# A change to a kernel

A Trainium2 kernel in raw Bass. Each change is traced through the code before it is run; then its result is given, and at the end why.

## The inputs

From the reference program:

~~~python
kernel_name = 'mk_decoder_preln_d1_seqx_r8_863f4c'
~~~

The reference program's inputs, by name, type and shape:

~~~text
x: float32 [64, 64, 128]
ctx_1024: float32 [64, 64, 128]
L0_attn_W_in: float32 [256, 128]
L0_attn_b_in: float32 [256]
L0_attn_W_s: float32 [128, 128]
L0_attn_b_s: float32 [128]
L0_attn_W_o: float32 [128, 128]
L0_attn_b_o: float32 [128]
L0_ffn_router_w: float32 [7, 128]
L0_ffn_routing_bias: float32 [7]
L0_ffn_sw1: float32 [352, 128]
L0_ffn_sw2: float32 [128, 352]
L0_ffn_sw3: float32 [352, 128]
L0_ffn_ew1: float32 [7, 352, 128]
L0_ffn_ew2: float32 [7, 128, 352]
L0_ffn_ew3: float32 [7, 352, 128]
~~~

## The kernel

This version passes the check below. Parts that the changes do not touch are left out, as marked.

~~~python
from contextlib import ExitStack
import numpy as np
import concourse.bass as bass
from concourse import mybir
F32 = mybir.dt.float32
F32R = mybir.dt.float32r
BF16 = mybir.dt.bfloat16
I32 = mybir.dt.int32
U32 = mybir.dt.uint32
ALU = mybir.AluOpType
ACT = mybir.ActivationFunctionType
AX_X = mybir.AxisListType.X
P = 128
NSEQ, T, D = 64, 64, 128
TOK = NSEQ * T
NT = TOK // P
CT = 4
NC = NT // CT
CW = CT * P
NE = 7
SH = NE
HID = 352
KC = 3
KW = [128, 128, HID - 256]
NS = (TOK - NE) // P + NE
# ... lines 26 to 29 left out
CAP = TOK + P
TABLE = NE * CAP + (NS - NT) * P
EPS = 1e-5
BIG = 1e30
class Track:
    def __init__(self, sem):
        self.sem, self.n = sem, 0
    def __call__(self, ins, by=1):
        self.n += by
        ins.then_inc(self.sem, by)
        return (self.sem, self.n)
def after(eng, *marks):
    for m in marks:
        if m is not None:
            eng.wait_ge(m[0], m[1])
def program(nc, x, ctx, ctxT, w_gT, w_v, b_in, w_sT, b_s, w_oT, b_o, router, r_bias, w13, w2, out):
    pe, dve, act, pool, sp = nc.tensor, nc.vector, nc.scalar, nc.gpsimd, nc.sync
    stack = ExitStack()
    with stack:
        def sem(name):
            return stack.enter_context(nc.semaphore(name))
        def sb(name, shape, dt=F32, at=stack, side=None):
            return at.enter_context(nc.sbuf_tensor(name, shape, dt, side=side))
        pe_done, dve_done, act_done, pool_done = (Track(sem(n)) for n in ("pe_done", "dve_done", "act_done", "pool_done"))
        bank = [stack.enter_context(nc.psum_tensor(f"bank{i}", [P, 512], F32)) for i in range(8)]
        def load(eng, dst, src, name):
            s = sem(name)
            eng.dma_start(dst, src).then_inc(s, 16)
# ... lines 58 to 60 left out
        dist = nc.dram_tensor("dist", [NSEQ, T, T], F32, kind="Internal").ap()
        routed = nc.dram_tensor("routed", [TABLE, ROW], F32, kind="Internal").ap()
        xr = sb("xr", [P, NT, D])
# ... lines 64 to 66 left out
        minus_r = sb("minus_r", [P, P], F32R)
        w2_sb = sb("w2_sb", [P, NE + 1, KC, D])
        rt = sb("rt", [P, NE + 1])
        ident = sb("ident", [P, P])
        iota_i = sb("iota_i", [P, P], I32)
        iota_f = sb("iota_f", [P, P])
# ... lines 73 to 81 left out
        x_in = [load(sp, xr[:, c * CT:(c + 1) * CT, :], rows(x)[:, c * CT:(c + 1) * CT, :], f"x_in{c}") for c in range(1)]
        cn = sb("cn", [P, NT, D])
        bounds = sb("bounds", [P, 2, NT])
        def fetch_table(func):
            act_done(act.activation(scratch[:, :], ident[0:1, 0:1], func))
            after(act, (act_done.sem, act_done.n))
# ... lines 88 to 90 left out
        m_ident = pool_done(pool.affine_select(out=ident[:, :], in_=ident[:, :], compare_op=ALU.not_equal, fill=1.0,
                                               base=0, pattern=[[-1, P]], channel_multiplier=1))
# ... lines 93 to 117 left out
        Q = NSEQ
# ... lines 119 to 121 left out
        dd = sb("dd", [P, HT2, T], at=early, side="right")
# ... lines 123 to 125 left out
        W = sb("W", [P, HT2 + 1])
        swap = sb("swap", [P, P])
        both = sb("both", [P, Q], BF16)
        crossing = sb("crossing", [P, T])
        mirror = sb("mirror", [P, 4])
        pool_done(pool.memset(R[:, 0, :], BIG))
        pool_done(pool.memset(R[:, 1:, 0:1], BIG))
        pool_done(pool.memset(W[:, 0:1], 1.0))
        after(pool, m_iota)
# ... lines 135 to 141 stand in the diff
            for t in range(CT):
# ... lines 143 to 157 stand in the diff
            w_g = sb("w_g", [P, D], at=st)
            w_val = sb("w_val", [P, D], at=st)
            w_s = sb("w_s", [P, D], at=st)
            w_sv = sb("w_sv", [P, D], at=st)
            w_o = sb("w_o", [P, D], at=st)
            bias = sb("bias", [P, 6], at=st)
            bo = sb("bo", [P, D], at=st)
            bo_hi = sb("bo_hi", [P, D], F32R, at=st)
            bo_lo = sb("bo_lo", [P, D], at=st)
            bo_2 = sb("bo_2", [P, D], F32R, at=st)
            one = sb("one", [P, P], at=st)
            one_r = sb("one_r", [P, P], F32R, at=st)
# ... lines 170 to 175 left out
            halves = sb("halves", [P, 2, P], F32R, at=st)
            normT = sb("normT", [P, 2, P], F32R, at=st)
            xn = sb("xn", [P, 2, CT, D], at=st)
            xnT = sb("xnT", [P, 2, CW], at=st)
            keep = sb("keep", [P, 2, CW], at=st)
            sv = sb("sv", [P, 2, CW], at=st)
            gv = sb("gv", [P, 2, CW], at=st)
            h = sb("h", [P, 2, CW], at=st)
            sn = sb("sn", [P, 2, CT, D], at=st)
            sT = sb("sT", [P, 2, CW], at=st)
            d2 = sb("d2", [P, 2, CT, T], at=early, side="right")
            m_w = [load(act, w_g[:, :], w_gT, "l_wg"), load(act, w_val[:, :], w_v, "l_wv"), load(act, w_s[:, :], w_sT, "l_ws"),
                   load(act, bias[:, 0:2], b_in, "l_bin"), load(act, bias[:, 2:3], b_s, "l_bs"), load(act, w_o[:, :], w_oT, "l_wo")]
            m_bo = load(act, bo[:, :], b_o.rearrange("(a d) -> a d", a=1).broadcast_to([P, D]), "l_bo")
            cn_in, cT_in = {}, {}
            for c in range(1, NC + 4):
                if c < NC:
                    x_in.append(load(sp, xr[:, c * CT:(c + 1) * CT, :], rows(x)[:, c * CT:(c + 1) * CT, :], f"x_in{c}"))
                if 0 <= c - 3 < NC:
                    k = c - 3
                    cn_in[k] = load(sp, cn[:, k * CT:(k + 1) * CT, :], rows(ctx)[:, k * CT:(k + 1) * CT, :], f"cn_in{k}")
                if 0 <= c - 4 < NC:
                    k = c - 4
                    cT_in[k] = load(sp, cT[:, k * CW:(k + 1) * CW], ctxT[:, k * CW:(k + 1) * CW], f"cT_in{k}")
            m_rt = load(sp, rt[:, :], router, "rt_in")
            m_w13 = {e: load(sp, w13_sb[:, e, :] if e < NE else w13_sh[:, :], w13[:, e, :], f"w13_in{e}") for e in range(NE, -1, -1)}
            m_w2 = {e: load(sp, w2_sb[:, e, :, :], w2[:, e, :, :], f"w2_in{e}") for e in range(NE, -1, -1)}
            m = pool_done(pool.memset(one[:, :], 1.0))
            after(pool, m)
            m_one = pool_done(pool.affine_select(out=one[:, :], in_=one[:, :], compare_op=ALU.is_ge, fill=0.0,
                                                 base=1, pattern=[[0, P]], channel_multiplier=-1))
            m_sel = pool_done(pool.memset(pick[:, :, :, :], 0.0))
# ... lines 208 to 231 stand in the diff
            dist_rows = dist.rearrange("k i j -> (k i) j").rearrange("(n p) j -> p n j", p=P)
            SC = NSEQ // NC
            def fetch_distances(c):
                sp.wait_ge(s_dist[c % 2], (c // 2 + 1) * 16)
                for u in range(2):
                    sp.dma_start(near[u * Q + c * SC:u * Q + (c + 1) * SC, :, :],
                                 dist[c * SC:(c + 1) * SC, u * HT2:(u + 1) * HT2, :]).then_inc(s_near, 16)
            def old(name, c):
                return hist.get((name, c))
            def mark(name, c, m):
                hist[(name, c)] = m
                return m
            def need(name, c):
                assert c < 0 or (name, c) in hist, (name, c)
                return hist.get((name, c))
# ... lines 247 to 262 stand in the diff
                after(pool, m_xn)
                mark("xadd", c, pool_done(pool.tensor_tensor(xr[:, s, :], xr[:, s, :], xn[:, b, :, :], ALU.add)))
                after(act, m_t, need("SVp", c - 2))
                mark("xnT", c, act_done(act.copy(xnT[:, b, :], X_T[:, :])))
            def gates_of(c):
                b = c % 2
                after(pe, need("xnT", c), m_w[0], need("keep", c - 1))
                mark("Zp", c, pe_done(pe.matmul(Z[:, :], w_g[:, :], xnT[:, b, :], start=True, stop=True)))
                after(pe, m_fold, need("tanh", c - 1))
# ... lines 272 to 278 stand in the diff
            def squares(c):
                b = c % 2
                after(act, cn_in[c], need("sq", c - 2))
# ... lines 282 to 316 stand in the diff
                    after(pool, m)
                    mark("shift1", c, pool_done(pool.tensor_scalar(shift1[:, b, :], shift1[:, b, :], -1.0, None, ALU.mult)))
                m = pool_done(pool.tensor_tensor(norms[:, c, 0, :], rstds[:, 1, s], rstds[:, 1, s], ALU.mult))
                after(pool, m)
                m = pool_done(pool.tensor_scalar(norms[:, c, 0, :], norms[:, c, 0, :], -D * EPS, float(D), ALU.mult, ALU.add))
                parts = halves[:, b, 0:64].rearrange("p (a k) -> p a k", a=2)
                after(pool, m, need("sq", c), m_halves, need("normt", c - 2))
                m = pool_done(pool.tensor_copy(parts[:, :, 0:CT], norms[:, c, :, :]))
                after(pool, m)
# ... lines 326 to 332 stand in the diff
                if own < CT:
                    after(act, need("shift1", c), need("sTt", c - 2))
                    for t in range(own, CT):
                        n = c * CT + t
                        mark("sn", c, act_done(act.activation(sn[:, b, t, :], xr[:, n, :], ACT.Identity, bias=shift1[:, b, t:t + 1], scale=rstds[:, 1, n:n + 1])))
            def state_turned(c):
                b = c % 2
                after(pe, need("sn_dve", c), need("sn", c) if c < NC - 2 else None, need("sT", c - 1))
# ... lines 341 to 347 stand in the diff
                after(act, m_nt)
# ... lines 349 to 356 stand in the diff
                    pe_done(pe.matmul(o[:, a], cT[:, c * CW + t * P:c * CW + (t + 1) * P], sT[:, b, a], start=True, stop=False, skip_group_check=True))
                    pe_done(pe.matmul(o[:, a], pick_r[:, 0, t, :], normT[:, b, :], start=False, stop=False, skip_group_check=True))
                    mark(("ABt", t), c, pe_done(pe.matmul(o[:, a], normT[:, b, :], pick_r[:, 1, t, :], start=False, stop=True, skip_group_check=True)))
                mark("ABp", c, need(("ABt", CT - 1), c))
            def evict(c):
                b = c % 2
                after(act, need("ABp", c))
                if c >= 2:
                    act.wait_ge(s_dist[b], c // 2 * 16)
# ... lines 366 to 423 stand in the diff
                m_sel = pool_done(pool.affine_select(out=side, in_=side, compare_op=ALU.not_equal, fill=1.0,
# ... lines 425 to 477 stand in the diff
            state_turned(c + 1)
            product(c)
            evict(c)
            product(c + 1)
            evict_last()
            m_dist = [(s_near, ((NC - 1) * 2 + SC) * 16)]
            stage1_end = [(t.sem, t.n) for t in (pe_done, dve_done, act_done, pool_done)]
        m1 = pool_done(pool.iota(prio_i[:, :], [[-1, NE]], base=NE, channel_multiplier=0))
        m2 = pool_done(pool.iota(i128_i[:, :], [[P, NT]], base=0, channel_multiplier=0))
        after(pool, m1)
        pool_done(pool.tensor_copy(prio[:, :], prio_i[:, :]))
        after(pool, m2)
# ... lines 490 to 494 left out
        m1 = pool_done(pool.memset(tri[:, :], 1.0))
        m2 = pool_done(pool.memset(restart[:, :, :], 1.0))
# ... lines 497 to 501 left out
        pool_done(pool.affine_select(out=tri[:, :], in_=tri[:, :], compare_op=ALU.is_gt, fill=0.0,
                                     base=0, pattern=[[1, P]], channel_multiplier=-1))
# ... lines 504 to 530 left out
            after(pool, m)
            m = pool_done(pool.memset(mirror[a * HT2:(a + 1) * HT2, 3:4], (2 * T if a == 3 else T) - 0.5))
        m_mirror = m
        after(pool, m_mirror)
# ... lines 535 to 540 stand in the diff
            nl = sb("nl", [P, HT2, T], BF16, at=st)
            yu = sb("yu", [P, HT2, T], BF16, at=st)
            gate2 = sb("gate2", [P, HT2, T + 1], BF16, at=st)
# ... lines 544 to 563 left out
            ahead = [a[0:Q, :, :].rearrange("q i j -> q (i j)") for a in (dd, near)]
            back = [a[Q:P, :, :].rearrange("q i j -> q (i j)") for a in (dd, near)]
            for r in blocks:
                a = slice(r.start * T, r.stop * T)
                act_done(act.activation(ahead[0][:, a], ahead[1][:, a], ACT.Sqrt))
                m_dd.append(act_done(act.activation(back[0][:, a], back[1][:, ::-1][:, a], ACT.Sqrt)))
            after(sp, m_tri, m_dd[-1])
            m_rb = load(sp, rb[:, :], r_bias.rearrange("(a e) -> a e", a=1).broadcast_to([P, NE]), "l_rb")
            spare = routed[NE * CAP:, :].rearrange("(k p) r -> p k r", p=P)
            m_spare = load(sp, spare, fill[:, None, :].to_broadcast([P, NS - NT, ROW]), "spare_out")
            row_dd = [next((m_dd[k] for k, r in enumerate(blocks) if r.start == i), None) for i in range(HT2)]
            def keep_busy(count):
                for _ in range(count):
                    pe_done(pe.matmul(bank[5][:, :], warm[:, 0:P], warm[:, :], start=True, stop=True))
# ... lines 578 to 601 stand in the diff
                m_gate[k] = act_done(act.mul(gate2[:, r, 1:], nl[:, r, :], 2.0 * T))
            def stops(k):
                r = ROWS[k]
                n = r.stop - r.start
                after(dve, m_up[r.stop - 1])
                m_stop[k] = dve_done(dve.tensor_tensor(stop[:, r, 1:], yu[:, r, :], even[:, None, :].to_broadcast([P, n, T]), ALU.add))
# ... lines 608 to 658 left out
            m_total = dve_done(dve.tensor_tensor(total[:, :], last[:, 1:], meet[:, :], ALU.add))
# ... lines 660 to 663 left out
            m_slot = dve_done(dve.scalar_tensor_tensor(slot[:, :], total[:, :], least[:, :], crossing[:, :], ALU.is_le, ALU.mult))
# ... lines 665 to 667 left out
            m = dve_done(dve.tensor_scalar(W[:, HT2:HT2 + 1], best[:, :], mirror[:, 0:1], mirror[:, 1:2], ALU.mult, ALU.add))
            after(dve, m_dF[len(ROWS) - 1])
            for i in range(HT2 - 1, 0, -1):
# ... lines 671 to 676 stand in the diff
            after(dve, m, m_wd)
            for k in range(2):
                dve_done(dve.tensor_copy(Wd[0:Q, k, :, 0:HT2], W[0:Q, None, k:k + HT2].to_broadcast([Q, 2, HT2])))
            for k in range(2):
                turned = W[Q:P, ::-1][:, k:k + HT2]
                m = dve_done(dve.tensor_copy(Wd[Q:P, k, :, HT2:T], turned[:, None, :].to_broadcast([Q, 2, HT2])))
            after(pe, m)
            for k in range(2):
                m = pe_done(pe.matmul(WT[:, k * Q:(k + 1) * Q], Wd[:, k, :, :].rearrange("q a i -> q (a i)"), both[:, :], start=True, stop=True))
# ... lines 686 to 692 left out
            stage2_end = [m_paths] + [(t.sem, t.n) for t in (dve_done, act_done, pool_done)]
# ... lines 694 to 710 left out
        ekc, skc = (room.take(NS, NE, parts=1) for _ in range(2))
        ekf, ekr, started_at = (room.take(NS, parts=1) for _ in range(3))
# ... lines 713 to 716 left out
        middle = sb("middle", [P, NT])
        reach = sb("reach", [P, NT])
        shift = sb("shift", [P, NT])
# ... lines 720 to 725 stand in the diff
        fetch_table(ACT.Silu)
        for e in (pe, dve, act, pool, sp):
            after(e, *stage2_end)
        m_id = pool_done(pool.iota(pay[:, :, ROW - 1:].bitcast(I32), [[P, NT], [1, 1]], base=0, channel_multiplier=1))
        ALIGN, X_T, RING, Y, ROUTE = bank[0], bank[2], (bank[3], bank[4], bank[5], bank[1]), bank[6], bank[7]
# ... lines 731 to 733 left out
        m = dve_done(dve.tensor_tensor(middle[:, :], bounds[:, 0, :], bounds[:, 1, :], ALU.add))
        m2 = dve_done(dve.tensor_tensor(reach[:, :], bounds[:, 1, :], bounds[:, 0, :], ALU.subtract))
        after(dve, m)
        m_mid = dve_done(dve.tensor_scalar(middle[:, :], middle[:, :], -0.5, None, ALU.mult))
# ... lines 738 to 740 left out
        def distance_to_middle(c):
            after(act, m_mid, m_iota, old("al", c - 2))
            for t in range(CT):
                mark(("abs", t), c, act_done(act.activation(mk[:, c % 2, t, :], iota_f[:, :], ACT.Abs,
                                                            bias=middle[:, c * CT + t:c * CT + t + 1])))
# ... lines 746 to 768 left out
        def normed(c):
            if c < OWN:
                dve.wait_ge(*old("rstd", c))
# ... lines 772 to 780 left out
        def turned(c):
# ... lines 782 to 785 left out
        def keep_turned(c):
            act.wait_ge(*old("turned", c))
# ... lines 788 to 905 left out
        def store_x3(c):
            after(sp, old("x3", c))
            sp.dma_start(rows(out)[:, c * CT:(c + 1) * CT, :], xr[:, c * CT:(c + 1) * CT, :]).then_inc(s_x3, 16)
        def shared():
            last, m_y = None, None
            for c in range(NC):
# ... lines 912 to 923 left out
                m_mid = multiply(c, 1, *last)
                if c >= 2:
                    finish_x3(c - 1, m_y)
# ... lines 927 to 946 stand in the diff
            for t in range(CT):
                r = slice(t * P, (t + 1) * P)
                for k in range(KC - 1):
                    pe.matmul(o[t][:, 0:D], h[0:KW[k], c % 2, k, r], w2_sb[0:KW[k], SH, k, :], start=(k == 0), stop=False, skip_group_check=True)
            after(pe, old("assigned", 0)[1])
            turn_x(0)
            high_x(0)
            low_x(0)
            after(pe, m_h)
            k, order = KC - 1, (3, 2, 0, 1)
            for t in order:
                r = slice(t * P, (t + 1) * P)
# ... lines 959 to 1066 left out
            next(assign, None)
        for _ in expert:
            pass
        m_end, m_rows, m_ek = old("assigned", 0)
# ... lines 1071 to 1077 stand in the diff
            for c in range(4):
                store_x3(c)
            after(sp, m_end)
            sp.load(fill_reg, fill_at[0:1, 0:NE])
            for e in range(NE):
                base = sp.snap(fill_reg[e], min_val=e * CAP, max_val=e * CAP + TOK)
                sp.dma_start(routed[bass.ds(base, P), :], fill[:, :]).then_inc(s_end[e], 16)
            for c in range(4, NC - 2):
                store_x3(c)
            sp.wait_ge(s_put, NT * 16)
            after(sp, m_rows, m_spare, *((s_end[e], 16) for e in range(NE)))
            for s in range(NS):
# ... lines 1090 to 1093 left out
                if s >= XB:
                    sp.wait_ge(s_o[(s - XB) % 4], ((s - XB) // 4 + 1) * 16)
                base = sp.snap(row_reg[s % 4], min_val=0, max_val=TABLE - P)
                sp.dma_start(xs[:, s % XB, :], routed[bass.ds(base, P), :]).then_inc(s_xi[s % XB], 16)
        def pe_tiles():
            up_reg = [pe.alloc_register(f"up_expert{k}") for k in range(4)]
            down_reg = [pe.alloc_register(f"down_expert{k}") for k in range(4)]
            pe.load(up_reg, up_at[0:1, 0:4])
            for s in range(NS + 2):
                i, j, k = s % 2, (s + 1) % 2, s % 4
                if s < NS:
                    base = pe.snap(up_reg[k], min_val=0, max_val=(NE - 1) * 2 * HID)
                    pe.wait_ge(s_xT, s + 1)
                    if s >= 2:
                        pe.wait_ge(s_h, s - 1)
                    left = xs_hi[:, i, :], xs_lo[:, i, :]
                    if s == 1:
                        pe.wait_ge(*old("x3", NC - 1))
                    three(A[i][:, 0:HID], left, (hi_flat[:, bass.ds(base, HID)], lo_flat[:, bass.ds(base, HID)])).then_inc(s_a, 1)
                    if s == 0:
                        pe.wait_ge(*old(("x3", 3), NC - 1))
                    three(U[i][:, 0:HID], left, (hi_flat[:, bass.ds(base + HID, HID)], lo_flat[:, bass.ds(base + HID, HID)])).then_inc(s_u, 1)
                if k == 0:
# ... lines 1117 to 1142 stand in the diff
                if s < NS:
                    act.wait_ge(s_a, s + 1)
# ... lines 1145 to 1177 stand in the diff
                pool.wait_ge(s_ys, s + 1)
                pool.indirect_dma_start(out_rows, bass.IndirectOffsetOnAxis(ap=xs[:, s % XB, ROW - 1:ROW].bitcast(U32), axis=0),
                                        y[:, s % 4, :], None, bounds_check=TOK - 1, oob_is_err=False,
# ... lines 1181 to 1186 stand in the diff
        dve_tiles()
        pool_tiles()
        after(sp, *((s_o[k], 16 * len(range(k, NS, 4))) for k in range(4)))
_OUTS = [((64, 64, 128), "float32")]
def kernel(**inputs):
# ... lines 1192 to 1213 left out
    for name, a in args_np.items():
        a = _np.ascontiguousarray(a)
        arrays[f"in_{name}"] = a
        args.append(nc.dram_tensor(f"in_{name}", a.shape, _mybir.dt.from_np(a.dtype), kind="ExternalInput").ap())
    args.append(nc.dram_tensor("out_0", (64, 64, 128), _mybir.dt.float32, kind="ExternalOutput").ap())
# ... lines 1219 to 1221 left out
~~~

## The check

Each version is built for the chip and then run in the instruction-level simulator with its race detector on. The run must end, and the outputs must be finite and agree with the reference within bounds. A version can fail by a data race, a semaphore race, a deadlock, NaN or inf, wrong values, a read of memory that it has not written, or a refusal by the build. The simulator fills memory that was never written with NaN and refuses most reads of bytes that still belong to an earlier tile.

## Change 1, to the kernel above

~~~diff
--- before.py
+++ after.py
@@ -135,7 +135,7 @@
         pool_done(pool.tensor_scalar(even[:, :], iota_f[:, 0:T], 2.0, None, ALU.mult))
         m_early = pool_done(pool.tensor_scalar(odd[:, :], iota_f[:, 0:T], 2.0, 1.0, ALU.mult, ALU.add))
         bn_read = []
-        def moments(k, c, src_ready):
+        def ln_stats(k, c, src_ready):
             g = len(bn_read) % BNR
             after(dve, src_ready, bn_read[-BNR] if len(bn_read) >= BNR else None)
             marks = [dve_done(dve.bn_stats(bn[:, g, t, :], xr[:, c * CT + t, :])) for t in range(CT)]
@@ -143,15 +143,11 @@
                 after(dve, marks[t])
                 m = dve_done(dve.bn_aggr(mvs[:, k, c * CT + t, :], bn[:, g, t, :]))
             bn_read.append(m)
-            return m
-        def rstd_of(k, c, m):
             s = slice(c * CT, (c + 1) * CT)
             after(dve, m)
             m = dve_done(dve.tensor_scalar(ve[:, k, s], mvs[:, k, s, 1], EPS, None, ALU.add))
             after(pool, m, m_half)
             return pool_done(pool.tensor_tensor(rstds[:, k, s], ve[:, k, s], half[:, s], ALU.pow))
-        def ln_stats(k, c, src_ready):
-            return rstd_of(k, c, moments(k, c, src_ready))
         def normalise(k, n, dst):
             return dve_done(dve.tensor_scalar(dst, xr[:, n, :], mvs[:, k, n, 0:1], rstds[:, k, n:n + 1], ALU.subtract, ALU.mult))
         with ExitStack() as st:
@@ -208,24 +204,21 @@
             X_T, Z, SV, OUT, S_T, NORM, AB = bank[0:7]
             after(act, m_ident)
             fetch_table(ACT.Sigmoid)
+            after(act, m_w[3], m_w[4])
+            act_done(act.mul(bias[:, 3:4], bias[:, 0:1], -1.0))
+            m_nb = act_done(act.mul(bias[:, 4:5], bias[:, 2:3], -1.0))
             def keep_warm(count):
                 for _ in range(count):
                     pe_done(pe.matmul(bank[7][:, :], warm[:, 0:P], warm[:, :], start=True, stop=True))
             after(pe, m_warm)
-            keep_warm(14)
+            keep_warm(8)
             after(pe, m_w[1], m_w[2])
-            m_wsv = pe_done(pe.matmul(OUT[:, 0:D], w_val[:, :], w_s[:, :], start=True, stop=True))
+            pe_done(pe.matmul(OUT[:, 0:D], w_val[:, :], w_s[:, :], start=True, stop=True))
             after(pe, m_w[3])
-            m_bin = pe_done(pe.matmul(NORM[:, 0:1], w_s[:, :], bias[:, 1:2], start=True, stop=True))
-            keep_warm(2)
-            after(act, m_wsv)
-            m_fold = act_done(act.copy(w_sv[:, :], OUT[:, 0:D]))
-            def fold_biases():
-                after(act, m_w[3], m_w[4])
-                act_done(act.mul(bias[:, 3:4], bias[:, 0:1], -1.0))
-                m_nb = act_done(act.mul(bias[:, 4:5], bias[:, 2:3], -1.0))
-                after(act, m_bin, m_nb)
-                return act_done(act.activation(bias[:, 5:6], NORM[:, 0:1], ACT.Identity, bias=bias[:, 4:5], scale=-1.0))
+            m = pe_done(pe.matmul(NORM[:, 0:1], w_s[:, :], bias[:, 1:2], start=True, stop=True))
+            after(act, m, m_nb)
+            act_done(act.copy(w_sv[:, :], OUT[:, 0:D]))
+            m_fold = act_done(act.activation(bias[:, 5:6], NORM[:, 0:1], ACT.Identity, bias=bias[:, 4:5], scale=-1.0))
             hist = {}
             s_dist = [sem("dist_even"), sem("dist_odd")]
             s_near = sem("near_in")
@@ -247,16 +240,12 @@
             def span(c):
                 return slice(c * CT, (c + 1) * CT)
             def stats_in(c):
-                mark("mom0", c, moments(0, c, x_in[c]))
-            def variance_in(c):
-                mark("rstd", c, rstd_of(0, c, need("mom0", c)))
-            def normed_in(c, ahead=None):
+                mark("rstd", c, ln_stats(0, c, x_in[c]))
+            def normed_in(c):
                 b, s = c % 2, span(c)
                 after(dve, need("rstd", c), need("xnT", c - 2), need("xadd", c - 2))
                 for t in range(CT):
                     m_xn = normalise(0, c * CT + t, xn[:, b, t, :])
-                    if t == 0 and ahead is not None:
-                        variance_in(ahead)
                 after(pe, m_xn, m_ident, need("xnT", c - 1))
                 for t in range(CT):
                     m_t = pe_done(pe.transpose(X_T[:, t * P:(t + 1) * P], xn[:, b, t, :], ident[:, :]))
@@ -272,7 +261,7 @@
                 mark("SVp", c, pe_done(pe.matmul(SV[:, :], w_sv[:, :], xnT[:, b, :], start=True, stop=True)))
             def squash(c):
                 b = c % 2
-                after(act, need("Zp", c), need("scan", c - 2), m_bias)
+                after(act, need("Zp", c), need("scan", c - 2))
                 mark("keep", c, act_done(act.activation(keep[:, b, :], Z[:, :], ACT.Sigmoid, bias=bias[:, 3:4], scale=-1.0)))
                 after(act, need("SVp", c))
                 mark("tanh", c, act_done(act.activation(sv[:, b, :], SV[:, :], ACT.Tanh, bias=bias[:, 5:6], scale=-1.0)))
@@ -282,35 +271,27 @@
                 for t in range(CT):
                     m = act_done(act.activation(sq[:, b, t, :], cn[:, c * CT + t, :], ACT.Square, accum_out=norms[:, c, 1, t:t + 1]))
                 mark("sq", c, m)
-            def values(c):
+            def scan_states(c):
                 b = c % 2
                 after(dve, need("keep", c), need("tanh", c))
-                mark("gv", c, dve_done(dve.scalar_tensor_tensor(gv[:, b, :], keep[:, b, :], 1.0, sv[:, b, :], ALU.subtract, ALU.mult)))
-            def scan_states(c):
-                b = c % 2
-                after(dve, need("gv", c))
+                m = dve_done(dve.scalar_tensor_tensor(gv[:, b, :], keep[:, b, :], 1.0, sv[:, b, :], ALU.subtract, ALU.mult))
+                after(dve, m)
                 m = dve_done(dve.memset(keep[:, b, 0:CW:T], 0.0))
                 after(dve, m, need("OUTp", c - 2))
                 mark("scan", c, dve_done(dve.tensor_tensor_scan(h[:, b, :], keep[:, b, :], gv[:, b, :], 0.0, ALU.mult, ALU.add)))
             def project(c):
                 b = c % 2
-                o = OUT if c < NC - 1 else SV
-                after(pe, m_bo2, need("x1", c - 1) if c < NC - 1 else need("tanh", c))
-                pe_done(pe.matmul(o[:, :], one_r[:, :], bo_2[:, None, :].to_broadcast([P, CT, D]), start=True, stop=False, skip_group_check=True))
+                after(pe, m_bo2, need("x1", c - 1))
+                pe_done(pe.matmul(OUT[:, :], one_r[:, :], bo_2[:, None, :].to_broadcast([P, CT, D]), start=True, stop=False, skip_group_check=True))
                 after(pe, need("scan", c), m_w[5])
                 for t in range(CT):
-                    m = pe_done(pe.matmul(o[:, t * D:(t + 1) * D], h[:, b, t * P:(t + 1) * P], w_o[:, :], start=False, stop=True, skip_group_check=True))
+                    m = pe_done(pe.matmul(OUT[:, t * D:(t + 1) * D], h[:, b, t * P:(t + 1) * P], w_o[:, :], start=False, stop=True, skip_group_check=True))
                 mark("OUTp", c, m)
             def joined(c):
-                s = span(c)
-                o = OUT if c < NC - 1 else SV
+                b, s = c % 2, span(c)
                 after(dve, need("OUTp", c), need("xadd", c))
-                mark("x1", c, dve_done(dve.tensor_tensor(xr[:, s, :], o[:, :].rearrange("p (t d) -> p t d", d=D), xr[:, s, :], ALU.add)))
-            def state_stats(c):
-                mark("mom1", c, moments(1, c, need("x1", c)))
-            def state_rows(c):
-                b, s = c % 2, span(c)
-                m_r2 = mark("rstd1", c, rstd_of(1, c, need("mom1", c)))
+                m_x1 = mark("x1", c, dve_done(dve.tensor_tensor(xr[:, s, :], OUT[:, :].rearrange("p (t d) -> p t d", d=D), xr[:, s, :], ALU.add)))
+                m_r2 = mark("rstd1", c, ln_stats(1, c, m_x1))
                 after(pool, m_r2, need("sn", c - 2))
                 if c < NC - 2:
                     m = pool_done(pool.tensor_tensor(shift1[:, b, :], mvs[:, 1, s, 0], rstds[:, 1, s], ALU.mult))
@@ -326,7 +307,7 @@
                 mark("halves", c, pool_done(pool.tensor_tensor(parts[:, :, CT:2 * CT], norms[:, c, :, :], parts[:, :, 0:CT].bitcast(F32), ALU.subtract)))
             def state_normed(c):
                 b = c % 2
-                own = 1 if c < NC - 2 else CT
+                own = 2 if c < NC - 2 else CT
                 after(dve, need("rstd1", c), need("sTt", c - 2))
                 for t in range(own):
                     mark("sn_dve", c, normalise(1, c * CT + t, sn[:, b, t, :]))
@@ -341,7 +322,7 @@
                 for t in range(CT):
                     m = pe_done(pe.transpose(S_T[:, t * P:(t + 1) * P], sn[:, b, t, :], ident[:, :]))
                 m_t = mark("sTt", c, m)
-                after(pe, need("halves", c), need("normT", c - 1), m_bias)
+                after(pe, need("halves", c), need("normT", c - 1), m_fold)
                 m_nt = mark("normt", c, pe_done(pe.transpose(NORM[:, 0:P], halves[:, b, :].bitcast(F32), ident[:, :])))
                 after(act, m_t, need("ABp", c - 2))
                 mark("sT", c, act_done(act.mul(sT[:, b, :], S_T[:, :], -2.0)))
@@ -349,8 +330,7 @@
                 mark("normT", c, act_done(act.copy(normT[:, b, :], NORM[:, 0:P])))
             def product(c):
                 b = c % 2
-                after(pe, need("sT", c), need("normT", c), m_pick, cT_in[c])
-                after(pe, *((need("d2", c - 1),) if c < NC - 1 else (need("xnT", c), need("keep", c))))
+                after(pe, need("sT", c), need("normT", c), m_pick, cT_in[c], need("d2", c - 1))
                 for t in range(CT):
                     a = slice(t * P, (t + 1) * P)
                     o = AB if c < NC - 1 else (X_T, Z)[t // 2]
@@ -366,58 +346,41 @@
                 for q in range(2):
                     r = slice(q * T, (q + 1) * T)
                     m = mark("d2", c, act_done(act.activation(d2[r, b, :, :], AB[r, :].rearrange("p (t j) -> p t j", t=CT)[:, :, r], ACT.Relu)))
+                after(sp, m)
+                sp.dma_start(dist_rows[:, c * CT:(c + 1) * CT, :], d2[:, b, :, :]).then_inc(s_dist[b], 16)
                 if c:
                     fetch_distances(c - 1)
-                after(sp, m)
-                sp.dma_start(dist_rows[:, c * CT:(c + 1) * CT, :], d2[:, b, :, :]).then_inc(s_dist[b], 16)
             def evict_last():
                 c, b = NC - 1, (NC - 1) % 2
-                for eng in (act, dve):
-                    eng.wait_ge(s_dist[b], c // 2 * 16)
+                act.wait_ge(s_dist[b], c // 2 * 16)
                 for part in range(2):
-                    eng, o = (act, dve)[part], (X_T, Z)[part]
                     two = slice(2 * part, 2 * part + 2)
-                    after(eng, need(("ABt", 2 * part + 1), c))
-                    done = []
+                    after(act, need(("ABt", 2 * part + 1), c))
+                    o = (X_T, Z)[part]
                     for q in range(2):
                         r = slice(q * T, (q + 1) * T)
-                        left = o[r, :].rearrange("p (t j) -> p t j", t=CT)[:, two, r]
-                        if part:
-                            done.append(dve_done(dve.tensor_scalar(d2[r, b, two, :], left, 0.0, None, ALU.max)))
-                        else:
-                            done.append(act_done(act.activation(d2[r, b, two, :], left, ACT.Relu)))
-                    for q in range(2):
-                        r = slice(q * T, (q + 1) * T)
+                        m = act_done(act.activation(d2[r, b, two, :], o[r, :].rearrange("p (t j) -> p t j", t=CT)[:, two, r], ACT.Relu))
                         queue = act if q else sp
-                        after(queue, done[q])
+                        if q == 0 and part:
+                            fetch_distances(c - 1)
+                        after(queue, m)
                         for t in range(2 * part, 2 * part + 2):
                             k = 2 * (c * CT + t) + q
                             queue.dma_start(near[k:P:Q, :, :], d2[r, b, t, :]).then_inc(s_near, 16)
-                fetch_distances(c - 1)
             stats_in(0)
-            variance_in(0)
             stats_in(1)
-            normed_in(0, 1)
-            keep_warm(2)
-            m_bias = fold_biases()
+            normed_in(0)
+            gates_of(0)
+            squash(0)
+            stats_in(2)
+            normed_in(1)
             after(act, m_one, m_bo)
             act_done(act.copy(one_r[:, :], one[:, :]))
             m_bohi = act_done(act.copy(bo_hi[:, :], bo[:, :]))
-            gates_of(0)
-            squash(0)
-            stats_in(2)
-            normed_in(1, 2)
-            squares(0)
             gates_of(1)
             squash(1)
-            after(dve, m_bohi, m_ident)
-            m = dve_done(dve.tensor_tensor(bo_lo[:, :], bo[:, :], bo_hi[:, :].bitcast(F32), ALU.subtract))
-            after(dve, m)
-            m = dve_done(dve.tensor_scalar(bo_lo[:, :], bo_lo[:, :], ident[:, 1:2], None, ALU.mult))
-            after(dve, m)
-            m_bo2 = dve_done(dve.scalar_tensor_tensor(bo_2[:, :], bo_hi[:, :].bitcast(F32), ident[:, 0:1], bo_lo[:, :], ALU.mult, ALU.add))
             stats_in(3)
-            normed_in(2, 3)
+            normed_in(2)
             for base in (0, 4, 32, 36):
                 side = pick[:, base // 32, :, :]
                 after(pool, m_sel)
@@ -425,53 +388,53 @@
                                                  base=-base, pattern=[[-1, CT], [0, P]], channel_multiplier=1))
             m_pick = m_sel
             m_halves = pool_done(pool.memset(halves[:, :, :].bitcast(F32), 0.0))
+            after(dve, m_bohi, m_ident)
+            m = dve_done(dve.tensor_tensor(bo_lo[:, :], bo[:, :], bo_hi[:, :].bitcast(F32), ALU.subtract))
+            after(dve, m)
+            m = dve_done(dve.tensor_scalar(bo_lo[:, :], bo_lo[:, :], ident[:, 1:2], None, ALU.mult))
+            after(dve, m)
+            m_bo2 = dve_done(dve.scalar_tensor_tensor(bo_2[:, :], bo_hi[:, :].bitcast(F32), ident[:, 0:1], bo_lo[:, :], ALU.mult, ALU.add))
+            squares(0)
             squares(1)
             for c in range(NC - 2):
-                values(c)
-                if c:
-                    state_rows(c - 1)
+                if c < NC - 3:
+                    gates_of(c + 2)
+                if c >= 2:
+                    evict(c - 2)
                 scan_states(c)
                 project(c)
-                gates_of(c + 2)
+                if c == NC - 3:
+                    gates_of(c + 2)
                 squares(c + 2)
-                if c >= 2:
-                    evict(c - 2)
-                if c + 4 < NC:
-                    stats_in(c + 4)
                 if c:
                     state_normed(c - 1)
                 squash(c + 2)
                 if c == 0:
                     after(act, m_pick)
                     m_pick = act_done(act.copy(pick_r[:, :, :, :], pick[:, :, :, :]))
-                else:
+                if c:
                     state_turned(c - 1)
+                if c + 4 < NC:
+                    stats_in(c + 4)
                 if c + 3 < NC:
-                    normed_in(c + 3, c + 4 if c + 4 < NC else None)
+                    normed_in(c + 3)
                 if c:
                     product(c - 1)
                 joined(c)
-                state_stats(c)
             c = NC - 2
-            values(c)
-            state_rows(c - 1)
+            evict(c - 2)
             scan_states(c)
             project(c)
-            evict(c - 2)
             state_normed(c - 1)
             state_turned(c - 1)
-            values(c + 1)
+            keep_warm(4)
+            scan_states(c + 1)
             joined(c)
-            scan_states(c + 1)
             project(c + 1)
             product(c - 1)
             keep_warm(5)
-            state_stats(c)
-            state_rows(c)
+            evict(c - 1)
             joined(c + 1)
-            evict(c - 1)
-            state_stats(c + 1)
-            state_rows(c + 1)
             state_normed(c)
             state_turned(c)
             state_normed(c + 1)
@@ -535,6 +498,8 @@
         loan = sb("loan", [P, NT, D])
         w13_hi = sb("w13_hi", [P, NE, 2 * HID], F32R)
         w13_lo = sb("w13_lo", [P, NE, 2 * HID], F32R)
+        w2_hi = sb("w2_hi", [P, NE, KC, D], F32R)
+        w2_lo = sb("w2_lo", [P, NE, KC, D], F32R)
         with ExitStack() as st:
             ROWS = [slice(0, 16), slice(16, 28), slice(28, 32)]
             mn = sb("mn", [P, 2, T], at=st)
@@ -578,24 +543,28 @@
             m_nl, m_up, m_gate, m_stop, m_dF = ({} for _ in range(5))
             hi_flat, lo_flat = (w[:, :, :].rearrange("p e h -> p (e h)") for w in (w13_hi, w13_lo))
             raw_flat = w13_sb[:, :, :].rearrange("p e h -> p (e h)")
+            raw2_flat, hi2_flat, lo2_flat = (w[:, 0:NE, :, :].rearrange("p e k d -> p (e k d)") for w in (w2_sb, w2_hi, w2_lo))
             LOW = bank[2:5] + bank[6:8]
             splits = -(-NE * 2 * HID // CW)
             weights = {}
-            def block(k):
-                return slice(k * CW, min((k + 1) * CW, NE * 2 * HID))
+            def pieces(flats, wide, loads):
+                cuts = [slice(a, min(a + CW, NE * wide)) for a in range(0, NE * wide, CW)]
+                return [tuple(f[:, a] for f in flats) + (loads[a.start // wide], loads[(a.stop - 1) // wide]) for a in cuts]
+            PIECES = pieces((raw_flat, hi_flat, lo_flat), 2 * HID, m_w13) + pieces((raw2_flat, hi2_flat, lo2_flat), KC * D, m_w2)
+            def rest_bank(k):
+                return LOW[k % len(LOW)][:, 0:PIECES[k][0].shape[1]]
             def high_part(k):
-                a = block(k)
-                after(act, m_w13[a.start // (2 * HID)], m_w13[(a.stop - 1) // (2 * HID)])
-                weights["hi", k] = act_done(act.copy(hi_flat[:, a], raw_flat[:, a]))
-                o = LOW[k % len(LOW)][:, 0:a.stop - a.start]
-                after(pe, m_w13[a.start // (2 * HID)], m_w13[(a.stop - 1) // (2 * HID)], weights.get(("lo", k - len(LOW))))
-                pe_done(pe.matmul(o, ident[:, :], raw_flat[:, a], start=True, stop=False))
+                raw, hi, lo, m1, m2 = PIECES[k]
+                after(act, m1, m2)
+                weights["hi", k] = act_done(act.copy(hi, raw))
+                o = rest_bank(k)
+                after(pe, m1, m2, weights.get(("lo", k - len(LOW))))
+                pe_done(pe.matmul(o, ident[:, :], raw, start=True, stop=False))
                 pe.wait_ge(*weights["hi", k])
-                weights["rest", k] = pe_done(pe.matmul(o, minus_r[:, :], hi_flat[:, a], start=False, stop=True))
+                weights["rest", k] = pe_done(pe.matmul(o, minus_r[:, :], hi, start=False, stop=True))
             def low_part(k):
-                a = block(k)
                 act.wait_ge(*weights["rest", k])
-                weights["lo", k] = act_done(act.copy(lo_flat[:, a], LOW[k % len(LOW)][:, 0:a.stop - a.start]))
+                weights["lo", k] = act_done(act.copy(PIECES[k][2], rest_bank(k)))
             def gates(k):
                 r = ROWS[k]
                 after(act, m_nl[r.stop - 1], m_pads)
@@ -671,6 +640,12 @@
                 after(dve, m)
                 m = dve_done(dve.scalar_tensor_tensor(junk[:, :], odd[:, :], W[:, i + 1:i + 2], dF[:, i, :], ALU.is_le, ALU.mult,
                                                       accum_out=W[:, i:i + 1]))
+                if i % 2 == 0 and 18 <= i <= 30:
+                    k = splits + (30 - i) // 2
+                    if k < len(PIECES):
+                        high_part(k)
+                    if k > splits:
+                        low_part(k - 1)
                 if i == 16:
                     after(pe, m)
                     keep_busy(16)
@@ -720,6 +695,8 @@
         XB = 12
         xs = sb("xs", [P, XB, ROW])
         h = sb("h_ffn", [P, 2, KC, CW])
+        hT_hi = sb("hT_hi", [P, 2, KC, P], F32R)
+        hT_lo = sb("hT_lo", [P, 2, KC, P], F32R)
         xs_hi = sb("xs_hi", [P, 2, P], F32R)
         xs_lo = sb("xs_lo", [P, 2, P], F32R)
         s_put, s_x3 = sem("s_put"), sem("x3_out")
@@ -927,20 +904,25 @@
                 last = m_up
                 yield
             finish_shared(m_mid, multiply(NC - 1, KC - 1, *last))
-        s_x, s_xh, s_xT, s_a, s_u, s_g, s_h, s_t, s_hT, s_y, s_ys = (sem("tile_" + n) for n in
-            ("x", "x_hi", "x_lo", "a", "u", "silu", "h", "turned", "hT", "y", "y_out"))
+        s_x, s_xh, s_xT, s_a, s_u, s_g, s_h, s_t, s_hh, s_hT, s_y, s_ys = (sem("tile_" + n) for n in
+            ("x", "x_hi", "x_lo", "a", "u", "silu", "h", "turned", "h_hi", "h_lo", "y", "y_out"))
         s_xi = [sem(f"tile_in{k}") for k in range(XB)]
         s_o = [sem(f"tile_put{k}") for k in range(4)]
-        X = [bank[7][:, CW - P:], bank[1][:, CW - P:]]
+        FIRST_X = [bank[7][:, CW - P:], bank[1][:, CW - P:]]
+        NEXT_X = [bank[3][:, CW - P:], bank[0][:, CW - P:]]
+        def X(s):
+            return (FIRST_X if s < 2 else NEXT_X)[s % 2]
         def turn_x(s):
             pe.wait_ge(s_xi[s % XB], (s // XB + 1) * 16)
-            pe.transpose(X[s % 2], xs[:, s % XB, 0:D], ident[:, :]).then_inc(s_x, 1)
+            if s >= 2:
+                pe.wait_ge(s_g, s - 1)
+            pe.transpose(X(s), xs[:, s % XB, 0:D], ident[:, :]).then_inc(s_x, 1)
         def high_x(s):
             act.wait_ge(s_x, s + 1)
-            act.copy(xs_hi[:, s % 2, :], X[s % 2]).then_inc(s_xh, 1)
+            act.copy(xs_hi[:, s % 2, :], X(s)).then_inc(s_xh, 1)
         def low_x(s):
             dve.wait_ge(s_xh, s + 1)
-            dve.tensor_tensor(xs_lo[:, s % 2, :], X[s % 2], xs_hi[:, s % 2, :].bitcast(F32), ALU.subtract).then_inc(s_xT, 1)
+            dve.tensor_tensor(xs_lo[:, s % 2, :], X(s), xs_hi[:, s % 2, :].bitcast(F32), ALU.subtract).then_inc(s_xT, 1)
         def finish_shared(m_mid, m_h):
             c, o = NC - 1, (Y, X_T, ALIGN, RING[1])
             after(pe, m_mid, m_w2[SH], old("x3", c - 1), old("xT", c), old("x2", c), free[("ring", 1)])
@@ -1071,7 +1053,7 @@
         A, U, Y, HT = (bank[3], bank[0]), (bank[4], bank[5]), (bank[7], bank[1]), (bank[6], bank[2])
         s_end = [sem(f"end_fill{e}") for e in range(NE)]
         out_rows = out.rearrange("b t d -> (b t) d")
-        w2_flat = w2_sb[:, :, :, :].rearrange("p e k d -> p (e k d)")
+        hi2_flat, lo2_flat = (w[:, :, :, :].rearrange("p e k d -> p (e k d)") for w in (w2_hi, w2_lo))
         def sp_tiles():
             row_reg = [sp.alloc_register(f"tile_row{k}") for k in range(4)]
             fill_reg = [sp.alloc_register(f"fill_row{k}") for k in range(NE)]
@@ -1117,26 +1099,25 @@
                     pe.load(down_reg, down_at[0:1, s:s + 4])
                 if k == 3:
                     pe.load(up_reg, up_at[0:1, s + 1:s + 5])
-                if s >= 4:
-                    pe.wait_ge(s_ys, s - 3)
-                if s + 2 < NS:
-                    if s < 2:
-                        pe.wait_ge(s_xT, s + 1)
-                    turn_x(s + 2)
-                if s >= 2:
-                    base = pe.snap(down_reg[k], min_val=0, max_val=(NE - 1) * KC * D)
-                    pe.wait_ge(s_hT, s - 1)
-                    for q in range(KC):
-                        m = pe.matmul(Y[i][:, 0:D], h[0:KW[q], i, q, 0:P], w2_flat[0:KW[q], bass.ds(base + q * D, D)],
-                                      start=(q == 0), stop=(q == KC - 1), skip_group_check=True)
-                    m.then_inc(s_y, 1)
                 if 1 <= s <= NS:
                     if s >= 3:
                         pe.wait_ge(s_hT, s - 2)
                     pe.wait_ge(s_h, s)
                     for q in range(KC):
-                        m = pe.transpose(HT[j][0:KW[q], q * P:(q + 1) * P], g[:, j, q * P:q * P + KW[q]], ident[:, :])
+                        m = pe.transpose(HT[j][:, q * P:(q + 1) * P], g[:, j, q * P:(q + 1) * P], ident[:, :])
                     m.then_inc(s_t, 1)
+                if s + 2 < NS:
+                    turn_x(s + 2)
+                if s >= 2:
+                    base = pe.snap(down_reg[k], min_val=0, max_val=(NE - 1) * KC * D)
+                    pe.wait_ge(s_hT, s - 1)
+                    if s >= 4:
+                        pe.wait_ge(s_ys, s - 3)
+                    for q, (left, right) in enumerate(((hT_hi, hi2_flat), (hT_hi, lo2_flat), (hT_lo, hi2_flat))):
+                        for k2 in range(KC):
+                            m = pe.matmul(Y[i][:, 0:D], left[:, i, k2, :], right[:, bass.ds(base + k2 * D, D)],
+                                          start=(q == 0 and k2 == 0), stop=(q == 2 and k2 == KC - 1), skip_group_check=True)
+                    m.then_inc(s_y, 1)
         def act_tiles():
             for s in range(NS + 1):
                 i, j = s % 2, (s + 1) % 2
@@ -1145,33 +1126,32 @@
                     if s >= 2:
                         act.wait_ge(s_t, s - 1)
                     act.activation(g[:, i, 0:HID], A[i][:, 0:HID], ACT.Silu).then_inc(s_g, 1)
-                if s + 2 < NS:
-                    act.wait_ge(s_u, s + 1)
-                    if s >= 2:
-                        act.wait_ge(s_y, s - 1)
-                    high_x(s + 2)
                 if s >= 1:
                     act.wait_ge(s_t, s)
                     if s >= 3:
                         act.wait_ge(s_y, s - 2)
-                    act.copy(h[:, j, 0:2, 0:P], HT[j][:, 0:2 * P].rearrange("p (k t) -> p k t", k=2))
-                    act.copy(h[0:KW[2], j, 2, 0:P], HT[j][0:KW[2], 2 * P:3 * P]).then_inc(s_hT, 1)
+                    act.copy(hT_hi[:, j, :, :].rearrange("p k t -> p (k t)"), HT[j][:, 0:KC * P]).then_inc(s_hh, 1)
+                if s + 2 < NS:
+                    high_x(s + 2)
         def dve_tiles():
             for s in range(NS + 2):
-                i, k = s % 2, (s - 2) % 4
+                i, j, k = s % 2, (s + 1) % 2, (s - 2) % 4
                 if s < NS:
                     dve.wait_ge(s_u, s + 1)
                     dve.wait_ge(s_g, s + 1)
                     dve.tensor_tensor(g[:, i, 0:HID], U[i][:, 0:HID], g[:, i, 0:HID], ALU.mult).then_inc(s_h, 1)
-                if s >= 2:
-                    dve.wait_ge(s_y, s - 1)
-                if s + 2 < NS:
-                    low_x(s + 2)
+                if 1 <= s <= NS:
+                    dve.wait_ge(s_hh, s)
+                    dve.tensor_tensor(hT_lo[:, j, :, :].rearrange("p k t -> p (k t)"), HT[j][:, 0:KC * P],
+                                      hT_hi[:, j, :, :].rearrange("p k t -> p (k t)").bitcast(F32), ALU.subtract).then_inc(s_hT, 1)
                 if s >= 2:
                     n = s - 2
+                    dve.wait_ge(s_y, s - 1)
                     if n >= 4:
                         dve.wait_ge(s_o[k], n // 4 * 16)
                     dve.tensor_scalar(y[:, k, :], Y[i][:, 0:D], xs[:, n % XB, D:D + 1], None, ALU.mult).then_inc(s_ys, 1)
+                if s + 2 < NS:
+                    low_x(s + 2)
         def pool_tiles():
             pool.wait_ge(s_x3, NC * 16)
             for s in range(NS):
@@ -1181,6 +1161,8 @@
                                           compute_op=ALU.add).then_inc(s_o[s % 4], 16)
         after(pe, m_ek, *m_w2.values(), *(free[("ring", i)] for i in range(NR)), free[("h", 0)], free[("h", 1)])
         after(act, free[("h", 0)], free[("h", 1)], free[("g", 0)], free[("g", 1)])
+        m_zero = act_done(act.mul(g[:, :, HID:KC * P], iota_f[:, 0:2 * (KC * P - HID)].rearrange("p (a b) -> p a b", a=2), 0.0))
+        after(pe, m_zero)
         sp_tiles()
         pe_tiles()
         act_tiles()
~~~

### Trace

1. The hunks, in order.
 - `moments`/`rstd_of` merge back into `ln_stats`: buffers `bn`, `mvs`, `ve`, `rstds`.
 - Bias folding moves earlier and `m_bias` goes: `bias`, `w_sv`, banks OUT and NORM.
 - `stats_in`, `normed_in` lose the look-ahead; `squash` loses `m_bias`.
 - `values` merges into `scan_states`; `project` and `joined` always use OUT; `joined` takes over the state statistics.
 - `state_normed` uses `own = 2`; `state_turned` waits `m_fold`; `product` always waits `d2` of c-1.
 - `evict` issues its store before the fetch; the Relus of `evict_last` run wholly on ACT.
 - The stage-1 schedule is reordered.
 - `w2_hi`, `w2_lo` are added, with `PIECES`, built inside the DVE loop over i.
 - `hT_hi`, `hT_lo` are added; X becomes a function over banks 7, 1 and then 3, 0.
 - The expert loop gets a split down projection, `s_hh`, and a zeroing of `g`.

2. Does `squash` read `bias` too early? ACT runs `after(act, m, m_nb)` before `m_fold`; the count `m_nb` also covers the earlier write of `bias[:, 3:4]`. `bias[:, 5:6]` is read by Tanh after `SVp`, whose PE instruction waited `m_fold`. The same wait covers `w_sv` and the ACT reads of OUT and NORM before PE rewrites those banks. Closed by `after(pe, m_fold, need("tanh", c - 1))`.

3. The `need` assertions, NC = 8. Before the loop: stats 0..3, normed 0..2, gates and squash 0..1, squares 0..1.
 - c=0: gates 2 needs xnT2, keep1, tanh1, all marked. squash 2 needs scan0, marked just before. normed 3 needs rstd3, xnT2, SVp1. joined 0 needs sq0.
 - c=2: gates 4, evict 0 (ABp0 from c=1), scan 2, squash 4, turned 1, product 1 with d2 0 marked.
 - c=4: normed 7 uses rstd7 from c=3. joined 4 needs sn2 and normt2, set in c=3.
 - c=5: gates 7 comes after project 5; keep6 and tanh6 came in c=4.
 - Tail: evict 4, scan 6, project 6 (x1 of 5), turned 5, scan 7 (OUTp5), joined 6, project 7 (x1 of 6), product 5 (d2 of 4), evict 5, joined 7 (sn5), normed and turned 6 and 7. product 6 finds d2 5; product 7 finds d2 6.
 No key is missing.

4. Can the stage-1 queues lock? In the tail DVE runs scan 6, normalise 5, scan 7, joined 6; PE runs project 6, turned 5, project 7. project 7 waits x1 6, which waits OUTp6, earlier on PE. turned 5 waits DVE work that precedes scan 7. In c=0 DVE ends with joined 0, and project 0 needs only scan 0. No cycle follows.

5. product 7 writes X_T and Z without the old `xnT`/`keep` waits. It waits d2 6, an ACT instruction after both bank reads on the ACT queue; the Trainium skill calls that queue strict FIFO, and `act_done` rises with it. OUT is protected for chunk 7 by x1 6.

6. Distances. The d2 slot for chunk 7 is 1; `act.wait_ge(s_dist[b], c // 2 * 16)` waits 48, the stores of 1, 3, 5. Fetches 0..5 come from evict 1..6 and fetch 6 from `evict_last` at part 1: it waits 64 on the even semaphore, stores 0, 2, 4, 6. Is a wait ambiguous? The fetch of c-1 precedes the store of c+1 on SP, so only stores already counted can meet it. `s_near` totals 7·2 + 8 = 22 transfers, equal to `(NC - 1) * 2 + SC`. Closed.

7. w2 splitting. w13 has 7·704 = 4928 columns, 10 pieces; w2 has 7·384 = 2688, 6 pieces; 16 in all. The even i from 30 to 18 give k = 10..16: high 10..15, low 10..15. Piece 15 is 128 columns. Load indices stay within 0..6. LOW has five banks, and `weights.get(("lo", k - len(LOW)))` guards reuse: for k=15 it is lo 10, recorded earlier. The calls for the first ten are left out. In these calls ACT and PE wait on nothing from the DVE loop, so no cycle arises from them. The last ACT write is inside `stage2_end`, which PE waits. Whether the bank of WT lies in LOW is left out; nothing printed shows it.

8. Space. `w2_hi` and `w2_lo` add 2·10752 = 21504 bytes per partition; `hT_hi` and `hT_lo` add 6144. Many allocations are left out, so the total cannot be formed. This remains a residual risk.

9. X placement. FIRST_X serves s = 0, 1 in banks 7, 1; NEXT_X uses columns 384..511 of banks 3, 0, beyond A's 352. turn_x(2) at PE trip 0 waits `s_g >= 1`, so Silu of tile 0 has left bank 3. Tile 2's A there waits `s_xT >= 3`, after both ACT and DVE read X(2). Y of tile 0 enters bank 7 at trip 2, after `s_xT >= 1`. The start flags therefore clear no live group.

10. `high_x(s+2)` lost `act.wait_ge(s_u, s + 1)`. Can it overwrite `xs_hi[s % 2]` while tile s still reads it? It waits `s_x >= s+3`, incremented by the transpose that follows A(s) and U(s) on PE; the Trainium skill states that MATMULs start and complete in program order. The low half waits `s_xh`, hence the same. Closed.

11. HT, hT and g. At trip s, PE writes HT[j] after `s_hT >= s-2`, the subtract of tile s-3, which followed ACT's copy through `s_hh`. ACT rewrites `hT_hi[j]` after `s_y >= s-2`, the product of tile s-3; DVE follows `s_hh`. At s=3 these are 1 and 1. Y[i] waits `s_ys >= s-3`. ACT and DVE reads of one HT bank are serial by `s_hh`. Silu reuses g[i] after `s_t >= s-1`.

12. The extra transpose columns 352..383 of g: `m_zero` writes both slots from finite `iota_f` times 0.0, and PE waits it. The multiply writes only 0:HID, so the zeros last. g's declaration is left out; the slice needs 384 columns. w2 rows 96..127 of chunk 2 come from a full-partition load, so every operand byte is written. The nine matmuls form one group: start only at the first, stop only at the ninth. All operands are F32R.

13. Deadlock in the tiles. Trip s on PE: A, U; HT of s-1 (needs DVE's product s-1); turn_x(s+2) (needs Silu s, for which A(s) suffices); Y of s-2 (needs lo of s-2). ACT before Silu s does hi of s-2 and high_x(s+1), both fed by PE trip s-1. DVE before `s_hT` for s-2 passes y of s-4 and low_x(s), fed by PE trip s-2. First trips: s=0 yields `s_x` 3 after Silu 0. Last trips: HT of NS-1 at NS, Y of NS-1 at NS+1 with `s_hT = NS` from DVE trip NS. No circular wait is found.

14. No fault emerges. The riskiest new access is overwriting `xs_hi` without the `s_u` wait; the line closing it is `pe.transpose(X(s), ...).then_inc(s_x, 1)`, behind A and U on PE. Remaining doubt rests on the unprinted space total and bank choices. The forecast is a pass.

Verdict before the run: it passes the check (chance of passing: 77 in 100).

### Result

The version passed the check.

## Why change 1 passed

A near version failed with a data race:

~~~text
PsumBankConflict: PSUM bank conflict (core 0): Activation READ(bank7) and the earlier DVE READ(bank7) both use PSUM bank 7, partitions 0-31, and nothing orders them: the earlier instruction is DVE instruction #696 and engine Activation is only synchronized with DVE instructions through #692.
[cut]
~~~

From that version to this one:

~~~diff
--- before.py
+++ after.py
@@ -909,14 +909,19 @@
         s_xi = [sem(f"tile_in{k}") for k in range(XB)]
         s_o = [sem(f"tile_put{k}") for k in range(4)]
-        X = [bank[7][:, CW - P:], bank[1][:, CW - P:]]
+        FIRST_X = [bank[7][:, CW - P:], bank[1][:, CW - P:]]
+        NEXT_X = [bank[3][:, CW - P:], bank[0][:, CW - P:]]
+        def X(s):
+            return (FIRST_X if s < 2 else NEXT_X)[s % 2]
         def turn_x(s):
             pe.wait_ge(s_xi[s % XB], (s // XB + 1) * 16)
-            pe.transpose(X[s % 2], xs[:, s % XB, 0:D], ident[:, :]).then_inc(s_x, 1)
+            if s >= 2:
+                pe.wait_ge(s_g, s - 1)
+            pe.transpose(X(s), xs[:, s % XB, 0:D], ident[:, :]).then_inc(s_x, 1)
         def high_x(s):
             act.wait_ge(s_x, s + 1)
-            act.copy(xs_hi[:, s % 2, :], X[s % 2]).then_inc(s_xh, 1)
+            act.copy(xs_hi[:, s % 2, :], X(s)).then_inc(s_xh, 1)
         def low_x(s):
             dve.wait_ge(s_xh, s + 1)
-            dve.tensor_tensor(xs_lo[:, s % 2, :], X[s % 2], xs_hi[:, s % 2, :].bitcast(F32), ALU.subtract).then_inc(s_xT, 1)
+            dve.tensor_tensor(xs_lo[:, s % 2, :], X(s), xs_hi[:, s % 2, :].bitcast(F32), ALU.subtract).then_inc(s_xT, 1)
         def finish_shared(m_mid, m_h):
             c, o = NC - 1, (Y, X_T, ALIGN, RING[1])
@@ -1095,10 +1100,4 @@
                 if k == 3:
                     pe.load(up_reg, up_at[0:1, s + 1:s + 5])
-                if s + 2 < NS:
-                    if s >= 4:
-                        pe.wait_ge(s_ys, s - 3)
-                    if s < 2:
-                        pe.wait_ge(s_xT, s + 1)
-                    turn_x(s + 2)
                 if 1 <= s <= NS:
                     if s >= 3:
@@ -1108,4 +1107,6 @@
                         m = pe.transpose(HT[j][:, q * P:(q + 1) * P], g[:, j, q * P:(q + 1) * P], ident[:, :])
                     m.then_inc(s_t, 1)
+                if s + 2 < NS:
+                    turn_x(s + 2)
                 if s >= 2:
                     base = pe.snap(down_reg[k], min_val=0, max_val=(NE - 1) * KC * D)
@@ -1132,7 +1133,4 @@
                     act.copy(hT_hi[:, j, :, :].rearrange("p k t -> p (k t)"), HT[j][:, 0:KC * P]).then_inc(s_hh, 1)
                 if s + 2 < NS:
-                    act.wait_ge(s_u, s + 1)
-                    if s >= 2:
-                        act.wait_ge(s_y, s - 1)
                     high_x(s + 2)
         def dve_tiles():
~~~

The easiest place to break was the sharing of PSUM banks between X, read by ACT in `high_x` and DVE in `low_x`, and Y, read by DVE for `y`. Y sits in `(bank[7], bank[1])`. In the near version X used those banks for every tile. ACT waited `s_y >= s - 1`, then read X(s+2). DVE waits for the same count before scaling Y(s-2), in the same bank. Neither waited for the other.

The message shows this as two reads of bank 7. The pair is likely `high_x(4)` against the `y` scaling of tile 0. The DVE order fits: #692 as the `hT_lo` subtract of tile 0, #696 as that scaling, four DVE instructions later.

`return (FIRST_X if s < 2 else NEXT_X)[s % 2]` moves X to banks 3 and 0 from tile 2 on. There DVE reads only X, behind `s_xh`; Silu's read of A precedes the transpose through `pe.wait_ge(s_g, s - 1)`; the next A waits for `s_xT`.

The rule comes from the message, and the Trainium skill agrees: two engines may not use one bank and quadrant at once, two reads included. Before the change, X and Y also shared banks, but DVE ran `low_x(s + 2)`, behind `s_xh`, before scaling Y.

On a chip. No chip run of this version is shown, and a pass in the simulator leaves that open.

The trace in hindsight. The forecast was right. Step 9 decided it: it places X(2) in bank 3, after Silu of tile 0 and before the next A. It never tests ACT's X read against DVE's Y read, the near version's fault, and step 14 names the `xs_hi` overwrite as riskiest instead.

Step 13 is false in "needs Silu s, for which A(s) suffices": from s = 2, Silu s also needs `act.wait_ge(s_t, s - 1)`, met by PE's trip s-1, so the deadlock finding stands. Step 4's "project 0 needs only scan 0" is also too narrow: `project` waits for `m_bo2` and `m_w[5]` too. The first is DVE work queued before scan 0 and the second is a load, so no cycle follows.

The pass settles, for the build and simulator, the space doubt of step 8, WT's bank in step 7 and g's width in step 12, all of which rested on left-out lines.

To carry over. When a software-pipelined loop reorders reads of two tiles sharing a PSUM bank, check ACT reads against DVE reads too: a wait by both engines on the same PE count does not order them against each other.
